# A change to a kernel

A Trainium2 kernel in Tile for eight cores. Each change is traced through the code before it is run; then its result is given, and at the end why.

## The inputs

From the reference program:

~~~python
kernel_name = 'mk_conv_seq_d2_conv_nchw64_d6ac4a'
~~~

The reference program's inputs, by name, type and shape, before any split over the cores:

~~~text
x: bfloat16 [8, 64, 256, 256]
L0_conv_gauss_kernel: bfloat16 [9, 9]
L0_conv_w1: bfloat16 [64, 32]
L0_conv_b1: bfloat16 [32]
L0_conv_w2: bfloat16 [32, 1]
L0_conv_b2: bfloat16 [1]
L1_conv_Ws: bfloat16 [9, 64]
L1_conv_bs: bfloat16 [9]
L1_conv_W1: bfloat16 [12, 64]
L1_conv_b1: bfloat16 [12]
L1_conv_W2: bfloat16 [576, 12]
L1_conv_b2: bfloat16 [576]
L1_conv_std_ch: bfloat16 [576]
L1_conv_Wc: bfloat16 [64, 64, 3, 3]
L1_conv_bc: bfloat16 [64]
~~~

## The kernel

This version passes the check below. Parts that the changes do not touch are left out, as marked.

~~~python
import numpy as np
import ml_dtypes
import concourse.bass as bass
import concourse.tile as tile
from concourse import mybir
from concourse.libnrt import (
    PhysicalAddress,
    get_dma_mask_from_physical,
    logical_to_physical_core_id,
)
BF = mybir.dt.bfloat16
F32 = mybir.dt.float32
ALU = mybir.AluOpType
ACT = mybir.ActivationFunctionType
PSUM = bass.MemoryType.PSUM
C = 64
H = 256
W = 256
HID = 32
# ... lines 20 to 26 stand in the diff
LOW_ON_ACT = (3,)
SLOT_MODE = "ADPDPDPDA"
LOAD_AHEAD = 14
NX, NY = 17, 5
def input_shard_spec():
    return {"x": (("core_a", "core_b", "hbm"), None, None, None)}
# ... lines 33 to 40 left out
def _constants():
# ... lines 42 to 61 left out
    blocks = (p[:, None] // 32 == np.arange(4)[None, :]) * 1.0
    bfc = np.concatenate([ident, ones_row, sw, rb, blocks], axis=1)
    avg = np.zeros((128, 128))
    avg[p[:, None] % 64 == p[None, :] % 64] = 0.5
    fc = np.concatenate([avg, tapmask], axis=1)
    return bfc.astype(ml_dtypes.bfloat16), fc.astype(np.float32)
def kernel(tc: tile.TileContext, ins: dict, outs: list) -> None:
    nc = tc.nc
    V, S, G, PE, SP = nc.vector, nc.scalar, nc.gpsimd, nc.tensor, nc.sync
    x = ins["x"]
    out = outs[0]
    bfc_np, fc_np = _constants()
    bfc_d = nc.inline_tensor(bfc_np, name="bfc")
    fc_d = nc.inline_tensor(fc_np, name="fc")
    td = nc.dram_tensor("td", [23 * 24], BF)
    a_d = [nc.dram_tensor(f"a_d{g}", [2, 16, 512], BF) for g in range(5)]
    rz_d = [nc.dram_tensor(f"rz_d{i}", [2, 2048], BF) for i in range(NBAND)]
    enh_d = nc.dram_tensor("enh_d", [C, H, W], BF)
    land = nc.dram_tensor("land", [7, C, H * W], BF)
    npiece = len(PIECES)
    with tc.tile_pool(name="const", bufs=1) as cp:
        bfc = cp.tile(list(bfc_np.shape), BF, name="bfc")
        fc = cp.tile(list(fc_np.shape), F32, name="fcc")
        ident = bfc[:, 0:128]
        onesw = bfc[:, 128:287]
        sw = bfc[:, 287:411]
        rb = bfc[:, 411 : 411 + 896].rearrange("p (g m)->p g m", g=7)
        blocks = bfc[:, 1307:1311]
        avg = fc[:, 0:128]
        tapmask = fc[:, 128:137]
        stats = cp.tile([128, 4 * NBAND, 6], F32, name="stats")
        xrt = [cp.tile([128, 20, W], BF, name=f"xr{k}") for k in range(2)]
        xfirst = [
            xrt[u // 2][:].rearrange("p r w->p (r w)")[:, 2322 * (u % 2) : 2322 * (u % 2) + 2322]
            .rearrange("p (r w)->p r w", w=258)
            for u in range(EARLY)
        ]
        w = {}
        env = locals()
        env["prepare"] = lambda: _prepare(tc, ins, cp, env)
        _stage_a(tc, ins, cp, env)
        with tc.collective(
            replica_groups=[list(range(8))], shared_outs=[land[:, :, :]], sems=npiece
        ) as cc:
            _stage_b(tc, ins, outs, cp, cc, env)
def _prepare(tc, ins, cp, env):
    nc = tc.nc
    V, G, PE = (_InOrder(tc, e) for e in (nc.vector, nc.gpsimd, nc.tensor))
    tapmask, ident = env["tapmask"], env["ident"]
    w = env["w"]
# ... lines 112 to 117 left out
    ):
        w[name] = cp.tile(shape, dt, name=name)
    G.dma_start(out=w["bsr"][:], in_=bass.AP(ins["L1_conv_bs"], 0, [[0, 128], [1, 9]]))
    G.dma_start(out=w["wcn"][:], in_=ins["L1_conv_Wc"][:, :, :, :].rearrange("o c y x->o (c y x)"))
    G.dma_start(out=w["w1t"][:], in_=ins["L1_conv_W1"][:, :].rearrange("m c->c m"))
    G.dma_start(out=w["b1r"][:], in_=bass.AP(ins["L1_conv_b1"], 0, [[0, 128], [1, 12]]))
    for s in range(2):
        ps = slice(64 * s, 64 * s + 64)
        G.dma_start(out=w["wst"][ps, :], in_=ins["L1_conv_Ws"][:, :].rearrange("k c->c k"))
        G.dma_start(out=w["bcb"][ps, :], in_=ins["L1_conv_bc"][:].unsqueeze(1))
        G.dma_start(
            out=w["w2r"][ps].rearrange("c t m->c (t m)"),
            in_=ins["L1_conv_W2"][:, :].rearrange("(c t) m->c (t m)", t=9),
        )
        G.dma_start(out=w["b2r"][ps, :], in_=ins["L1_conv_b2"][:].rearrange("(c t)->c t", t=9))
        G.dma_start(out=w["sdr"][ps, :], in_=ins["L1_conv_std_ch"][:].rearrange("(c t)->c t", t=9))
    def layout(ptp):
        wst, wm, wsb, bsr, bsm, bsd, bsc, wcn, wc, bct, bcb, twice = (
            w[k] for k in ("wst", "wm", "wsb", "bsr", "bsm", "bsd", "bsc", "wcn", "wc", "bct", "bcb", "twice")
        )
        V.tensor_copy(bct[:], bcb[:])
        V.reduce_sum(wm[:], wst[:], axis=mybir.AxisListType.X)
        V.tensor_scalar(out=wm[:], in0=wm[:], scalar1=1.0 / 9, scalar2=None, op0=ALU.mult)
        V.memset(wsb[:], 0.0)
        for s in range(2):
            ps = slice(64 * s, 64 * s + 64)
            V.tensor_scalar(
                out=wsb[ps, 32 * s : 32 * s + 9], in0=wst[ps, :],
                scalar1=wm[ps, 0:1], scalar2=None, op0=ALU.subtract,
            )
        V.reduce_sum(bsm[:], bsr[:], axis=mybir.AxisListType.X)
        V.tensor_scalar(out=bsm[:], in0=bsm[:], scalar1=1.0 / 9, scalar2=None, op0=ALU.mult)
        V.tensor_scalar(out=bsd[:], in0=bsr[:], scalar1=bsm[:, 0:1], scalar2=None, op0=ALU.subtract)
        V.tensor_tensor(out=bsd[:], in0=bsd[:], in1=tapmask, op=ALU.mult)
        V.reduce_sum(bsc[:], bsd[:], axis=mybir.AxisListType.X)
        V.tensor_copy(twice[0:64, :], ident[0:64, 0:64])
        V.tensor_copy(twice[64:128, :], ident[64:128, 64:128])
        V.memset(wc[:], 0.0)
        wcv = wcn[:].rearrange("o (c t)->o c t", t=9)
        pw = ptp.tile([128, 14, 64], BF, name="pw", tag="pt")
        for t in range(9):
            for s in range(2):
                PE.transpose(
                    pw[64 * s : 64 * s + 64, t, :], wcv[:, :, t], ident[0:64, 0:64], tile_position=(0, 64 * s)
                )
        V.tensor_copy(wc[64:128, 0:3, 0:64], pw[64:128, 3:6, :])
        V.tensor_copy(wc[0:64, 3:6, 64:128], pw[0:64, 3:6, :])
        V.tensor_copy(wc[0:64, 0:3, 0:64], pw[0:64, 0:3, :])
        V.tensor_copy(wc[64:128, 0:3, 64:128], pw[64:128, 0:3, :])
        V.tensor_copy(wc[0:64, 3:6, 0:64], pw[0:64, 6:9, :])
        V.tensor_copy(wc[64:128, 3:6, 64:128], pw[64:128, 6:9, :])
    return layout
def _stage_a(tc, ins, cp, env):
    nc = tc.nc
    V, S, G, PE = (_InOrder(tc, e) for e in (nc.vector, nc.scalar, nc.gpsimd, nc.tensor))
    SP = _InOrder(tc, nc.sync)
    x = ins["x"]
    bfc, fc, ident, onesw, stats = (env[k] for k in ("bfc", "fc", "ident", "onesw", "stats"))
    td, a_d, rz_d, enh_d = (env[k] for k in ("td", "a_d", "rz_d", "enh_d"))
    with (
        tc.tile_pool(name="a1", bufs=1) as p1,
        tc.tile_pool(name="a2", bufs=2) as p2,
        tc.tile_pool(name="pk", bufs=1, space=PSUM) as pk,
        tc.tile_pool(name="pt", bufs=2, space=PSUM) as ptp,
        tc.tile_pool(name="pl", bufs=4, space=PSUM) as plp,
        tc.tile_pool(name="pz", bufs=1, space=PSUM) as pzp,
    ):
        xs = p1.tile([128, 33, 136, 8], BF, name="xs")
        xrt, xfirst = env["xrt"], env["xfirst"]
        def load_x(m, queue):
            xr = xrt[m % 2]
            o = 4 if m == 0 else 0
            n = 20 if m in (0, 7) else 16
            r0 = 16 * m
            for b in range(2):
                lo, hi = r0, r0 + 16
                if m == 0 and b == 1:
                    lo -= 4
                if m == 7 and b == 0:
                    hi += 4
                i0 = o - (r0 - lo)
                queue.dma_start(
                    out=xr[64 * b : 64 * b + 64, i0 : i0 + hi - lo, :],
                    in_=x[0, :, b * 128 + lo : b * 128 + hi, :],
                )
            if m == 0:
                G.memset(xr[0:64, 0:4, :], 0.0)
            if m == 7:
                G.memset(xr[64:128, 16:20, :], 0.0)
            return xr, o, n
# ... lines 208 to 250 stand in the diff
        def strips(m, e):
            xr, o, n = chunks[m]
            d0 = 0 if m == 0 else 16 * m + 4
            v = xr[:, 0:n, 4:252].rearrange("p r (k d)->p k r d", d=8)
            e.tensor_copy(xs[:, 1:32, d0 : d0 + n, :], v)
            e.tensor_copy(xs[:, 0, d0 : d0 + n, 4:8], xr[:, 0:n, 0:4])
            e.tensor_copy(xs[:, 32, d0 : d0 + n, 0:4], xr[:, 0:n, 252:256])
        hss = {}
        def kmap_hidden(g, jj, e=S, early=False):
            m = 2 * g + jj // 4
            xr, o, n = chunks[m]
            hp = (plp if early else pk).tile([128, 512], F32, name="hp", tag="lp" if early else "hp")
            for q in range(2):
                r = o + 4 * (jj % 4) + 2 * q
                PE.matmul(
                    hp[64 * q : 64 * q + 64, :], w1b[:], xr[:, r : r + 2, :],
                    start=True, stop=True, tile_position=(0, 64 * q),
                )
            hs = p2.tile([128, 512], BF, name="hs", bufs=9)
            if e is S:
                S.activation(hs[:], hp[:], ACT.Relu, bias=b1f[:, 0:1], scale=1.0)
            else:
                V.tensor_scalar(
                    out=hs[:], in0=hp[:], scalar1=b1f[:, 0:1], scalar2=0.0, op0=ALU.add, op1=ALU.max
                )
            hss[(g, jj)] = hs
        def kmap_sum(g, jjs):
            ksp = pk.tile([128, 128], F32, name="ksp", tag="hp")
            for jj in jjs:
                hs = hss.pop((g, jj))
                for ch in range(4):
                    off = 110 - 32 * ch - 2 * jj
                    PE.matmul(
                        ksp[:], w2w[:, off : off + 128], hs[:, 128 * ch : 128 * ch + 128],
# ... lines 285 to 287 left out
            S.activation(t0[:], ksp[:], ACT.Relu, bias=b2f[:, 0:1], scale=20.0)
            t1 = p1.tile([128, 128], F32, name="t1")
            S.activation(t1[:], t0[:], ACT.Square, bias=onec[:, 0:1], scale=1.0)
            return t1
        def kmap_out(t1, kg):
            t2 = p1.tile([128, 128], F32, name="t2")
            V.reciprocal(t2[:], t1[:])
            at = p1.tile([128, 128], BF, name="at")
            V.tensor_scalar(out=at[:], in0=t2[:], scalar1=-4.5, scalar2=None, op0=ALU.mult)
            SP.dma_start(
# ... lines 298 to 305 stand in the diff
                    in_=bass.AP(a_d[i // 2 if i < 4 else i // 4 + 1], b * 8192 + (i % 4) * 2048, [[0, 128], [1, 2048]]),
                )
                abs_[(i, b)] = ab
        def exponents(i, b):
            bt = p2.tile([128, 2, 32, 64], BF, name="bt", bufs=5)
            av = abs_.pop((i, b))[:].rearrange("p (r j c)->p j r c", r=8, j=32)
            for side in range(2):
                gv = gm[:, side, :].rearrange("p (r c)->p r c", r=8).unsqueeze(1)
                bv = bt[:, side, :, :].rearrange("p j (r c)->p j r c", r=8)
                V.tensor_tensor(
                    out=bv, in0=av, in1=gv.to_broadcast([128, 32, 8, 8]), op=ALU.mult
                )
            bts[(i, b)] = bt
        def exps(i, b):
            S.activation(bts[(i, b)][:], bts[(i, b)][:], ACT.Exp)
        def sums(i):
            zp = pzp.tile([128, 64], F32, name="zp")
            zps[i] = zp
            for j in range(32):
                for side in range(2):
                    for b in range(2):
                        PE.matmul(
                            zp[64 * b : 64 * b + 64, :], onesw[:, 63 - j : 127 - j],
                            bts[(i, b)][:, side, j, :],
                            start=(j == 0 and side == 0), stop=(j == 31 and side == 1),
                            tile_position=(0, 64 * b),
                        )
        def inverse_sums(i):
            rz = p2.tile([128, 64], BF, name="rz")
            with nc.allow_low_precision("weights are bf16"):
                V.reciprocal(rz[:], zps.pop(i)[:])
            for b in range(2):
                SP.dma_start(
# ... lines 339 to 341 left out
            for b in range(2):
                SP.dma_start(
                    out=rzb[64 * b : 64 * b + 64, :],
                    in_=bass.AP(rz_d[i], 2048 * b, [[0, 64], [1, 2048]]),
# ... lines 346 to 348 left out
        def turn(i, e):
# ... lines 350 to 352 left out
            pt = ptp.tile([128, 7, 128], BF, name="pt")
# ... lines 354 to 359 left out
            if e in ON_ACT:
                S.copy(xts[i][:, k0 : k0 + n, :], pt[:, 0:n, :])
            else:
                V.tensor_copy(xts[i][:, k0 : k0 + n, :], pt[:, 0:n, :])
        def lows(i, cidx):
# ... lines 365 to 367 left out
            for jj in range(8):
                j = 8 * cidx + jj
                for side in range(2):
                    for b in range(2):
                        PE.matmul(
                            lp[64 * b : 64 * b + 64, 64 * jj : 64 * jj + 64],
                            xt[:, j + side, 64 * b : 64 * b + 64],
                            bts[(i, b)][:, side, j, :],
                            start=side == 0, stop=side == 1,
                            tile_position=(0, 64 * b),
                        )
        def take_low(i, cidx):
            if cidx == 0:
                ts[i] = p2.tile([128, 2048], BF, name="t", bufs=2)
            e = S.copy if cidx in LOW_ON_ACT or i == NBAND - 1 else V.tensor_copy
            e(ts[i][:, 512 * cidx : 512 * cidx + 512], lps.pop((i, cidx))[:])
        def divide(i, e=G):
            t = ts[i]
            e.tensor_tensor(out=t[:], in0=t[:], in1=rzbs.pop(i)[:], op=ALU.mult)
        def add_x(i, engines=(G, G)):
            t = ts.pop(i)
# ... lines 389 to 392 left out
            for h, e in enumerate(engines):
                e.tensor_tensor(
# ... lines 395 to 397 left out
                    op=ALU.add,
                )
        def store(i):
            G.dma_start(
                out=enh_d[:, :, :].rearrange("c (b r) w->b c (r w)", b=2)[:, :, 2048 * i : 2048 * i + 2048],
                in_=enhs[i][:].rearrange("p r w->p (r w)"),
            )
        def statistics(i):
            ef = enhs.pop(i)[:].rearrange("p r w->p (r w)")
            for q in range(4):
# ... lines 408 to 436 stand in the diff
            nxt = i + 1 < NBAND
            if i in (1, 2):
                chunks[i + 3] = load_x(i + 3, SP)
            elif i in (5, 7):
                chunks[(i + 7) // 2] = load_x((i + 7) // 2, SP)
# ... lines 442 to 445 left out
            if nxt:
                exps(i + 1, 0)
                exponents(i + 1, 1)
            if kmap is not None:
                kmap_out(kmap, (i + 2) // 4 + 1)
                kmap = None
# ... lines 452 to 467 stand in the diff
            lows(i, 2)
            lows(i, 3)
            for cidx in range(2):
                take_low(i, cidx)
            if nxt:
# ... lines 473 to 478 stand in the diff
                take_low(i, cidx)
            if closes is not None:
# ... lines 481 to 498 stand in the diff
                        SP.dma_start(
# ... lines 500 to 509 stand in the diff
        store(i)
        statistics(i)
def _stage_b(tc, ins, outs, cp, cc, env):
    nc = tc.nc
    V, S, G, PE, SP = nc.vector, nc.scalar, nc.gpsimd, nc.tensor, nc.sync
    bfc, fc, ident, sw, rb, avg, tapmask, stats = (
        env[k] for k in ("bfc", "fc", "ident", "sw", "rb", "avg", "tapmask", "stats")
    )
    enh_d, land, out = env["enh_d"], env["land"], outs[0]
    npiece = env["npiece"]
    with (
        tc.tile_pool(name="b1", bufs=1) as p1,
        tc.tile_pool(name="bf", bufs=16) as pf,
        tc.tile_pool(name="b2", bufs=3) as p2,
    ):
        w = env["w"]
# ... lines 526 to 528 left out
        G, PE, V, S = (_InOrder(tc, e) for e in (nc.gpsimd, nc.tensor, nc.vector, nc.scalar))
# ... lines 530 to 533 left out
        with (
            tc.tile_pool(name="pm", bufs=2, space=PSUM) as pmp,
            tc.tile_pool(name="ps", bufs=1, space=PSUM) as psp,
            tc.tile_pool(name="pf", bufs=2, space=PSUM) as pfp,
        ):
            xbuf = env["xfirst"] + [p1.tile([128, 9, 258], BF, name=f"xu{i}")[:] for i in range(EARLY, NX)]
            ybuf = [p1.tile([128, 5, 258], BF, name=f"y{i}") for i in range(NY)]
            for i in range(EARLY, NX):
                G.memset(xbuf[i][:, :, 0:258:257], 0.0)
            for i in range(NY):
                G.memset(ybuf[i][:, :, 0:258:257], 0.0)
# ... lines 545 to 550 stand in the diff
                last = u == NUNIT - 1
                nr = 3 if last else 9
                xt = xbuf[u % NX]
                xu[u] = xt
                if u < EARLY:
                    return
                if last:
                    G.memset(xt[:, 0:nr, :], 0.0)
                for s in range(2):
                    lo, hi = 8 * u - 2 + s, 8 * u - 2 + s + nr
                    a, b = max(lo, 0), min(hi, H)
                    SP.dma_start(
                        out=xt[64 * s : 64 * s + 64, a - lo : b - lo, 1:257], in_=enh_d[:, a:b, :]
                    )
            def normalise(u, e=V):
                xt = xu[u]
                def norm(ps, r0, r1):
                    e.tensor_scalar(
                        out=xt[ps, r0:r1, 1:257], in0=xt[ps, r0:r1, 1:257],
                        scalar1=rstd[ps, 0:1], scalar2=nb[ps, 0:1], op0=ALU.mult, op1=ALU.add,
                    )
                if u == 0:
                    norm(slice(0, 128), 2, 9)
                    norm(slice(64, 128), 1, 2)
                elif u == NUNIT - 1:
                    norm(slice(0, 128), 0, 1)
                    norm(slice(0, 64), 1, 2)
                else:
                    norm(slice(0, 128), 0, 9)
            def dims(u):
                return (1, 256) if u == NUNIT - 1 else (2, 512)
            def xrows(u, r0, n):
                return xu[u][:, r0 : r0 + 2 * n - 1 : 2, :]
            def filt(u):
                nq, n = dims(u)
                np_ = 64 * nq
                fp = pfp.tile([128, 512], F32, name="fp", tag="fp")
                for q in range(nq):
                    mm(
                        fp[64 * q : 64 * q + 64, 0:n], wsb[:],
                        xrows(u, 4 * q + 1, n // 256)[:, :, 1:257],
                        start=True, stop=True, tile_position=(0, 64 * q),
                    )
                f = pf.tile([128, 512], BF, name="f")
                fs[u] = f
                S.activation(f[0:np_, 0:n], fp[0:np_, 0:n], ACT.Identity, bias=bsc[0:np_, 0:1], scale=1.0)
                sq = p2.tile([128, 512], BF, name="sq", bufs=8)
                S.activation(sq[0:np_, 0:n], fp[0:np_, 0:n], ACT.Square, bias=bsc[0:np_, 0:1], scale=1.0)
                ssq[u] = sq
            def square_sum(us):
                ss = pfp.tile([128, 128], F32, name="ss", tag="fp")
                for ug, u in enumerate(us):
                    nq, n = dims(u)
                    np_ = 64 * nq
                    sq = ssq.pop(u)
                    for c in range(n // 128):
                        end = max(v for v in us if dims(v)[1] > 128 * c)
                        mm(
                            ss[32 * c : 32 * c + 32, :], sw[0:np_, 60 - 4 * ug : 92 - 4 * ug],
                            sq[0:np_, 128 * c : 128 * c + 128],
                            start=ug == 0, stop=u == end, tile_position=(0, 32 * c),
# ... lines 612 to 630 stand in the diff
                nq, n = dims(u)
                np_ = 64 * nq
                rs, ug = sfn_of[u]
# ... lines 634 to 640 stand in the diff
                    return [(u, k, sl) for k, sl in enumerate(SLOTS)]
                return [(u, k, ("1", k)) for k in range(9)]
            pts = {}
            def spread(slot):
                u, k, sl = slot
                nq, n = dims(u)
# ... lines 647 to 656 left out
                else:
                    t = 6 + sl[1] if sl[0] == "S" else sl[1]
                    for q in range(nq):
# ... lines 660 to 662 left out
                    xv = xrows(u, dy, nq * n // 256)[:, :, dx : dx + 256].rearrange("p (q a) w->p q a w", q=nq)
                    n0 = nq
# ... lines 665 to 669 left out
                if mode == "D":
                    V.tensor_tensor(out=pv(pt), in0=pv(mp), in1=xv, op=ALU.mult)
                else:
                    mt = p2.tile([128, 2, 512], BF, name="mt", bufs=5)
                    S.copy(mt[:, 0:n0, 0:n], mp[:, 0:n0, 0:n])
                    if mode == "P":
                        G.tensor_tensor(out=pv(pt), in0=pv(mt), in1=xv, op=ALU.mult)
                    else:
                        return lambda: V.tensor_tensor(out=pv(pt), in0=pv(mt), in1=xv, op=ALU.mult)
            def add_up(slot):
                u, k, sl = slot
                nq, n = dims(u)
# ... lines 682 to 684 left out
                sp, pt = sps[u], pts.pop((u, k))
                if sl[0] == "P":
                    q = sl[2]
                    mine = [j for j in order if SLOTS[j][0] == "S" or SLOTS[j][2] == q]
# ... lines 689 to 691 left out
                else:
                    for q in range(nq):
                        mine = [j for j in order if sl[0] == "1" or SLOTS[j][0] == "S" or SLOTS[j][2] == q]
                        mm(sp[:, q, 0:n], ident, pt[:, q, 0:n], start=k == mine[0], stop=k == mine[-1])
                if k == order[-1]:
                    leaky(u)
            def leaky(u):
                nq, n = dims(u)
                sp = sps.pop(u)
                y = ybuf[u % NY]
                ys[u] = y
# ... lines 703 to 723 stand in the diff
                if u == first[pi] and h == 0 and e == 0:
                    ots[pi] = p2.tile([128, 8, 256], BF, name="ot")
                y = ys[u]
                if e == 0:
                    convs[(u, h)] = pfp.tile([128, 2, 256], F32, name="cp", tag="fp")
                c_ = convs[(u, h)]
                for kx in range(3):
                    mm(
                        c_[:], wc[:, 3 * e + kx, :], y[:, 2 * h + e : 2 * h + e + 2, kx : kx + 256],
                        start=e == 0 and kx == 0, stop=e == 1 and kx == 2,
                    )
                if e == 0:
                    return
                ot = ots[pi]
                a = 4 * (u - first[pi]) + 2 * h
                ct = p2.tile([128, 2, 256], BF, name="ct")
                S.activation(ct[:], c_[:], ACT.Identity, bias=bct[:, 0:1], scale=1.0)
                G.tensor_tensor(
                    out=ot[:, a : a + 2, :], in0=ct[:], in1=xrows(u, 4 * h + 2, 2)[:, :, 1:257], op=ALU.add
# ... lines 743 to 745 left out
            def ship(pi):
                r0, r1 = 8 * first[pi], 8 * first[pi + 1]
                npair = (r1 - r0) // 2
                ot = ots.pop(pi)
                for arm in tc.SwitchCoreId([mybir.EngineType.Pool, mybir.EngineType.SP], n=128):
                    lg = arm.logical
                    r = lg % 8
                    if r == 0:
                        if pi == 0:
                            cc.wait_entry_barrier(synchronizes=[land[:, :, :]])
                        for s in range(2):
                            SP.dma_start(
                                out=out[0, :, r0:r1, :].rearrange("c (a b) w->b c a w", b=2)[s],
                                in_=ot[64 * s : 64 * s + 64, 0:npair, :],
# ... lines 760 to 762 left out
                        SP.dma_start(
# ... lines 764 to 766 left out
                    else:
                        dst = logical_to_physical_core_id(lg - r, arm.node_id_4, trn_type="TRN2")
                        pa = PhysicalAddress.from_phys(dst)
                        cc.remote_dma(
                            land[r - 1, :, W * r0 : W * r1].rearrange("c (a b w)->b c a w", b=2, w=W),
                            ot[:, 0:npair, :].rearrange("p a w->p (a w)"),
# ... lines 773 to 777 left out
            groups, u0 = [], 0
            for g in GROUPS:
                groups.append(list(range(u0, u0 + g)))
                u0 += g
            assert u0 == NUNIT
            for u in range(min(NUNIT, LOAD_AHEAD)):
# ... lines 784 to 789 left out
            V.scalar_tensor_tensor(
                out=m2[:, 1:2], in0=mv[:, 0:1], scalar=mv[:, 0:1], in1=mv[:, 1:2], op0=ALU.mult, op1=ALU.add
# ... lines 792 to 797 left out
            V.scalar_tensor_tensor(
                out=var[:], in0=ms[:, 0:1], scalar=ms[:, 0:1], in1=ms[:, 1:2], op0=ALU.mult, op1=ALU.subtract
            )
            V.tensor_scalar(out=var[:], in0=var[:], scalar1=0.0, scalar2=-1.0, op0=ALU.min, op1=ALU.mult)
            V.tensor_scalar(out=var[:], in0=var[:], scalar1=1e-5, scalar2=None, op0=ALU.add)
            S.activation(var[:], var[:], ACT.Sqrt)
            V.reciprocal(rstd[:], var[:])
            V.scalar_tensor_tensor(
                out=nb[:], in0=ms[:, 0:1], scalar=-1.0, in1=rstd[:], op0=ALU.mult, op1=ALU.mult
            )
            normalise(0)
            filt(0)
            normalise(2, G)
            normalise(3, G)
            pooled = p1.tile([128, 1], F32, name="pooled")
            V.scalar_tensor_tensor(
                out=pooled[:], in0=ms[:, 0:1], scalar=rstd[:, 0:1], in1=nb[:], op0=ALU.mult, op1=ALU.add
            )
            pob = p1.tile([64, 128], BF, name="pob")
            V.tensor_copy(pob[:], pooled[0:64, :].to_broadcast([64, 128]))
            hb = pmp.tile([128, 2, 512], F32, name="mp")
            PE.matmul(hb[:, 0, 0:12], pob[:], w1t[:], start=True, stop=True)
            normalise(1)
            filt(1)
            hv = p1.tile([128, 12], F32, name="hv")
            V.tensor_tensor(out=hv[:], in0=hb[:, 0, 0:12], in1=b1r[:], op=ALU.add)
            V.tensor_scalar(out=hv[:], in0=hv[:], scalar1=0.0, scalar2=None, op0=ALU.max)
            pr = p1.tile([128, 9, 12], F32, name="pr")
            V.tensor_tensor(out=pr[:], in0=w2r[:], in1=hv[:].unsqueeze(1).to_broadcast([128, 9, 12]), op=ALU.mult)
            cf = p1.tile([128, 9], F32, name="cf")
            V.reduce_sum(cf[:], pr[:], axis=X_)
            V.tensor_tensor(out=cf[:], in0=cf[:], in1=b2r[:], op=ALU.add)
            cm = p1.tile([128, 1], F32, name="cm")
            V.reduce_sum(cm[:], cf[:], axis=X_)
            V.tensor_scalar(out=cm[:], in0=cm[:], scalar1=1.0 / 9, scalar2=None, op0=ALU.mult)
            V.tensor_scalar(out=cf[:], in0=cf[:], scalar1=cm[:, 0:1], scalar2=None, op0=ALU.subtract)
            c2 = p1.tile([128, 9], F32, name="c2")
            V.tensor_tensor(out=c2[:], in0=cf[:], in1=cf[:], op=ALU.mult)
# ... lines 836 to 841 stand in the diff
                out=cf[:], in0=cf[:], scalar=cv[:, 0:1], in1=sdr[:], op0=ALU.mult, op1=ALU.mult
            )
            cq = p1.tile([128, 4, 32], BF, name="cq")
            V.tensor_copy(cq[:, :, 0:9], cf[:].unsqueeze(1).to_broadcast([128, 4, 9]))
            ctq = pmp.tile([128, 2048], BF, name="ctq", tag="mp")
            PE.transpose(ctq[:, 0:128], cq[:].rearrange("p a t->p (a t)"), ident)
            ce = p1.tile([128, 2, 2, 32], BF, name="ce")
            G.memset(ce[:], 0.0)
# ... lines 850 to 855 stand in the diff
                out=mselp[:].rearrange("p d (e c)->p d e c", e=2),
                in0=ctq[:, 0:128].rearrange("p (e c)->p e c", e=2).unsqueeze(1).to_broadcast([128, 3, 2, 64]),
                in1=tapmask[:, 0:6].rearrange("p (e d)->p d e", d=3).unsqueeze(3).to_broadcast([128, 3, 2, 64]),
                op=ALU.mult,
# ... lines 860 to 869 stand in the diff
                )
# ... lines 871 to 876 stand in the diff
                    load(u + LOAD_AHEAD)
                gi = group_of[u]
                g = groups[gi]
                todo, closes = [], False
                if gi + 1 < len(groups):
                    nx = groups[gi + 1]
                    k = u - g[0] + 1
                    goal = nx[0] + (len(nx) if k >= len(g) - 1 else -(-len(nx) * k // (len(g) - 1)))
# ... lines 885 to 892 stand in the diff
                    work.append((1, lambda: scale_filters(u + 1)))
                work += [(1, lambda v=v: filt(v)) for v in todo]
                if closes:
                    work.append((len(nx), lambda: square_sum(nx)))
                if later:
                    work.append((1, lambda: scale_filters(u + 1)))
                convs_ = [(3, lambda it=(u - 2, h, e): conv(*it)) for h in range(2) for e in range(2) if u >= 2]
                while convs_ or work:
                    if convs_:
                        queue.append(convs_.pop(0))
                    if work:
                        queue.append(work.pop(0))
            def take(batches_left):
                goal = sum(wt for wt, _ in queue) / max(1, batches_left)
                got = 0
                while queue and got + queue[0][0] / 2 <= goal + 0.01:
                    wt, f = queue.pop(0)
                    got += wt
                    f()
            def drain():
                while queue:
                    queue.pop(0)[1]()
            allslots = [s for u in range(NUNIT) for s in slots_of(u)]
            batches = [allslots[i : i + 2] for i in range(0, len(allslots), 2)]
            due = {}
            for b, batch in enumerate(batches):
                for u, k, _ in batch:
                    due[(u, k)] = b + (2 if SLOT_MODE[k] == "P" else 1)
            orders = {u: sorted(range(9), key=lambda k: (due[(u, k)], k)) for u in range(NUNIT)}
            started = -1
            waiting = []
            for b, batch in enumerate(batches):
                products = []
                for slot in batch:
# ... lines 927 to 936 stand in the diff
                ready = [w for w in waiting if w[0] <= b]
                waiting = [w for w in waiting if w[0] > b]
                older = min((w[1][0] for w in ready), default=0)
                for w in ready:
                    if w[1][0] == older:
                        add_up(w[1])
                take((9 * (u + 1) - 2 * b) // 2)
                for w in ready:
                    if w[1][0] != older:
# ... lines 946 to 951 stand in the diff
                    conv(NUNIT - 2, h, e)
~~~

## The check

Each version is built for the chip and then run in the instruction-level simulator with its race detector on. The run must end, and the outputs must be finite and agree with the reference within bounds. A version can fail by a data race, a semaphore race, a deadlock, NaN or inf, wrong values, a read of memory that it has not written, or a refusal by the build. The simulator fills memory that was never written with NaN and refuses most reads of bytes that still belong to an earlier tile. Tile gives a tile its slot at its first write; tiles of one tag take their slots in the order in which the code first writes them, while other ready work may be reordered; a deadlock over slots is found when the kernel is built. The race detector takes semaphore waits and drains, with what follows from them, as order. Queue order serves between TensorE's matmuls and transposes, except in the row-tile case below; on another engine it does not order a compute instruction's write after an earlier compute instruction's read, whatever the distance. It also counts as data races, when nothing orders them, two engines on one PSUM bank and 32-partition quadrant, reads included; two matmuls from different row tiles of one tiling mode into one bank and quadrant; and two Pool instructions in which different Q7 cores both read or both write the same 16 partitions, the cores being counted from each operand's start partition. A wait on an engine's compute instruction covers its earlier compute instructions. Most reads of SBUF or PSUM bytes last written under another tensor's name are refused, padding included.

## Change 1, to the kernel above

~~~diff
--- before.py
+++ after.py
@@ -20,7 +20,7 @@
 STD_SPATIAL = 1.4142135623730951 / 3
 NBAND = 16
 NUNIT = 33
-GROUPS = [4, 4, 6, 6, 6, 7]
+GROUPS = [2, 2, 4, 6, 6, 6, 7]
 PIECES = [2] * 14 + [1] * 4
 EARLY = 4
 ON_ACT = (1, 3, 4)
@@ -208,43 +208,36 @@
         warm = p1.tile([128, 1], F32, name="warm")
         G.memset(warm[:], 0.0)
         S.activation(warm[:], warm[:], ACT.Exp)
+        w1s = p1.tile([128, 32], BF, name="w1s")
+        b1t = p1.tile([128, 1], BF, name="b1t")
+        w2s = p1.tile([128, 1], BF, name="w2s")
+        b2t = p1.tile([128, 1], BF, name="b2t")
+        S.dma_start(out=w1s[:], in_=bass.AP(ins["L0_conv_w1"], 0, [[0, 2], [32, 64], [1, 32]]))
+        S.dma_start(out=b1t[:], in_=bass.AP(ins["L0_conv_b1"], 0, [[0, 4], [1, 32], [1, 1]]))
         chunks = {0: load_x(0, SP)}
+        S.dma_start(out=w2s[:], in_=bass.AP(ins["L0_conv_w2"], 0, [[0, 4], [1, 32], [1, 1]]))
+        S.dma_start(out=b2t[:], in_=bass.AP(ins["L0_conv_b2"], 0, [[0, 128], [1, 1]]))
+        chunks[1] = load_x(1, SP)
         tt = p1.tile([23, 24], BF, name="tt")
         V.memset(tt[:], 1e30)
         G.dma_start(out=tt[7:16, 7:16], in_=ins["L0_conv_gauss_kernel"][:, :])
         G.dma_start(out=td[:].rearrange("(a b)->a b", a=23), in_=tt[:])
+        S.dma_start(out=bfc[:], in_=env["bfc_d"][:, :])
+        gw = p1.tile([128, 192], BF, name="gw")
+        G.dma_start(out=gw[:, 0:184], in_=bass.AP(td, 0, [[24, 16], [1, 8], [1, 184]]))
+        G.dma_start(out=fc[:], in_=env["fc_d"][:, :])
         w1b = p1.tile([128, 64], BF, name="w1b")
         V.memset(w1b[:], 0.0)
         w2w = p1.tile([128, 238], BF, name="w2w")
         V.memset(w2w[:], 0.0)
-        b1t = p1.tile([128, 1], BF, name="b1t")
-        b2t = p1.tile([128, 1], BF, name="b2t")
+        onec = p1.tile([128, 1], F32, name="onec")
+        V.memset(onec[:], 1.0)
         for b in range(2):
-            S.dma_start(out=w1b[64 * b : 64 * b + 64, 32 * b : 32 * b + 32], in_=ins["L0_conv_w1"][:, :])
-        S.dma_start(out=b1t[:], in_=bass.AP(ins["L0_conv_b1"], 0, [[0, 4], [1, 32], [1, 1]]))
-        for g in range(4):
-            q, b = g // 2, g % 2
-            S.dma_start(
-                out=w2w[32 * g : 32 * g + 32, 110 + 16 * b + q : 111 + 16 * b + q],
-                in_=ins["L0_conv_w2"][:, :],
-            )
-        S.dma_start(out=b2t[:], in_=bass.AP(ins["L0_conv_b2"], 0, [[0, 128], [1, 1]]))
-        chunks[1] = load_x(1, S)
-        SP.dma_start(out=bfc[:], in_=env["bfc_d"][:, :])
-        grev = p1.tile([128, 2, 64], BF, name="grev")
-        for r in range(8):
-            for side, queue in enumerate((G, SP)):
-                queue.dma_start(
-                    out=grev[:, side, 8 * r : 8 * r + 8],
-                    in_=bass.AP(td, 24 * r + 8 * side, [[24, 16], [1, 8], [1, 8]]),
-                )
-        S.dma_start(out=fc[:], in_=env["fc_d"][:, :])
+            ps = slice(64 * b, 64 * b + 64)
+            V.tensor_copy(w1b[ps, 32 * b : 32 * b + 32], w1s[ps, :])
         b1f = p1.tile([128, 1], F32, name="b1f")
         V.tensor_copy(b1f[:], b1t[:])
         b2f = p1.tile([128, 1], F32, name="b2f")
-        V.tensor_scalar(out=b2f[:], in0=b2t[:], scalar1=20.0, scalar2=None, op0=ALU.mult)
-        onec = p1.tile([128, 1], F32, name="onec")
-        V.memset(onec[:], 1.0)
         gm = p1.tile([128, 2, 64], BF, name="gm")
         G.memset(xs[:, 0, :, 0:4], 0.0)
         G.memset(xs[:, 32, :, 4:8], 0.0)
@@ -298,8 +291,8 @@
                 out=a_d[kg][:, :, :].rearrange("b j (h n)->h (b j) n", h=4), in_=at[:]
             )
         bts, zps, rzbs, abs_, xts, lps, ts, enhs = ({} for _ in range(8))
-        def load_a(i):
-            for b in range(2):
+        def load_a(i, halves=(0, 1)):
+            for b in halves:
                 ab = p2.tile([128, 2048], BF, name="ab", bufs=3)
                 SP.dma_start(
                     out=ab[:],
@@ -408,29 +401,41 @@
                 V.bn_stats(stats[:, 4 * i + q, :], ef[:, 512 * q : 512 * q + 512])
         for jj in range(4):
             kmap_hidden(0, jj, e=(S, V)[jj % 2], early=True)
+        for g in range(4):
+            q, b = g // 2, g % 2
+            ps, col = slice(32 * g, 32 * g + 32), 110 + 16 * b + q
+            V.tensor_copy(w2w[ps, col : col + 1], w2s[ps, :])
+        V.tensor_scalar(out=b2f[:], in0=b2t[:], scalar1=20.0, scalar2=None, op0=ALU.mult)
         kmap_out(kmap_sum(0, range(4)), 0)
         load_a(0)
         for jj in range(4, 8):
             kmap_hidden(0, jj, early=True)
         strips(0, V)
-        V.tensor_copy(gm[:], grev[:, :, ::-1])
+        gv = gw[:].rearrange("p (r c)->p r c", c=24)
+        for side in range(2):
+            V.tensor_copy(
+                gm[:, side, :].rearrange("p (r c)->p r c", c=8),
+                gv[:, :, 8 * side : 8 * side + 8][:, ::-1, ::-1],
+            )
         kmap_out(kmap_sum(0, range(4, 8)), 1)
+        load_a(1, (0,))
         chunks[2] = load_x(2, SP)
-        load_a(1)
+        load_a(1, (1,))
         layout = env["prepare"]()
         for e in range(5):
             turn(0, e)
         for b in range(2):
             exponents(0, b)
             exps(0, b)
+        exponents(1, 0)
         strips(1, V)
         chunks[3] = load_x(3, SP)
         for jj in range(4):
             kmap_hidden(1, jj, e=V, early=True)
-        exponents(1, 0)
         strips(2, G)
         strips(3, G)
         sums(0)
+        layout(ptp)
         items = [(1, jj) for jj in range(4, 8)] + [(g, jj) for g in (2, 3) for jj in range(8)]
         kmap = None
         for i in range(NBAND):
@@ -452,16 +457,19 @@
             if i + 2 < NBAND:
                 load_a(i + 2)
             closes = None
-            for it in items[:2]:
-                kmap_hidden(*it)
-                if it[1] == 7:
-                    closes = it[0]
-            del items[:2]
+            def hide():
+                nonlocal closes
+                if items:
+                    it = items.pop(0)
+                    kmap_hidden(*it)
+                    if it[1] == 7:
+                        closes = it[0]
             if nxt:
                 turn(i + 1, 0)
                 turn(i + 1, 1)
             lows(i, 0)
             lows(i, 1)
+            hide()
             if nxt:
                 turn(i + 1, 2)
             inverse_sums(i)
@@ -473,6 +481,8 @@
                 exps(i + 1, 1)
                 turn(i + 1, 3)
                 turn(i + 1, 4)
+            if i < 10:
+                hide()
             if i + 2 < NBAND:
                 exponents(i + 2, 0)
             for cidx in range(2, 4):
@@ -481,18 +491,16 @@
                 kmap = kmap_sum(closes, range(8))
             if nxt and i > 1:
                 statistics(i - 2)
-            if i == 1:
-                layout(ptp)
             if nxt:
                 sums(i + 1)
             if i in (4, 6, 8, 10):
                 strips(i // 2 + 2, G)
-            if i == 12:
+            if i == 10:
                 for u in range(EARLY):
                     G.memset(xfirst[u][:, :, 0:258:257], 0.0)
                 G.memset(xfirst[0][:, 0:2, :], 0.0)
-            if i == 13:
-                for u in range(EARLY):
+            if i in (11, 12):
+                for u in (2 * i - 22, 2 * i - 21):
                     for s in range(2):
                         lo, hi = 8 * u - 2 + s, 8 * u + 7 + s
                         a = max(lo, 0)
@@ -500,10 +508,10 @@
                             out=xfirst[u][64 * s : 64 * s + 64, a - lo : hi - lo, 1:257], in_=enh_d[:, a:hi, :]
                         )
         i = NBAND - 1
+        statistics(i - 2)
         divide(i - 1, V)
         add_x(i - 1, (G, V))
         store(i - 1)
-        statistics(i - 2)
         statistics(i - 1)
         divide(i, V)
         add_x(i, (V, V))
@@ -545,6 +553,10 @@
             first = np.cumsum([0] + PIECES).tolist()
             piece_of = {u: pi for pi in range(npiece) for u in range(first[pi], first[pi + 1])}
             xu, fs, sfn_of, ys, ots, sps, ssq = {}, {}, {}, {}, {}, {}, {}
+            on_vector = []
+            def vector_step(n=1):
+                for _ in range(min(n, len(on_vector))):
+                    on_vector.pop(0)()
             def mm(*a, **k):
                 return PE.matmul(*a, **k)
             def load(u):
@@ -612,19 +624,23 @@
                         )
                 sd = p1.tile([128, 128], F32, name="sd")
                 S.activation(sd[:], ss[:], ACT.Sqrt)
-                V.tensor_scalar(
-                    out=sd[:], in0=sd[:], scalar1=1.0 / STD_SPATIAL, scalar2=1e-10 / STD_SPATIAL,
-                    op0=ALU.mult, op1=ALU.add,
-                )
                 rc = p1.tile([128, 128], BF, name="rc")
-                with nc.allow_low_precision("bf16 filters"):
-                    V.reciprocal(rc[:], sd[:])
                 rs = p2.tile([128, 512], BF, name="rs", bufs=2)
-                V.tensor_tensor(
-                    out=rs[:].rearrange("p (b n)->p b n", b=4),
-                    in0=rc[:].unsqueeze(1).to_broadcast([128, 4, 128]),
-                    in1=env["blocks"].unsqueeze(2).to_broadcast([128, 4, 128]), op=ALU.mult,
-                )
+                def inverse():
+                    V.tensor_scalar(
+                        out=sd[:], in0=sd[:], scalar1=1.0 / STD_SPATIAL, scalar2=1e-10 / STD_SPATIAL,
+                        op0=ALU.mult, op1=ALU.add,
+                    )
+                    with nc.allow_low_precision("bf16 filters"):
+                        V.reciprocal(rc[:], sd[:])
+                def spread_out():
+                    V.tensor_tensor(
+                        out=rs[:].rearrange("p (b n)->p b n", b=4),
+                        in0=rc[:].unsqueeze(1).to_broadcast([128, 4, 128]),
+                        in1=env["blocks"].unsqueeze(2).to_broadcast([128, 4, 128]), op=ALU.mult,
+                    )
+                on_vector.append(inverse)
+                on_vector.append(spread_out)
                 for v in us:
                     sfn_of[v] = (rs, v - us[0])
             def scale_filters(u):
@@ -634,7 +650,11 @@
                 rp = pfp.tile([128, 512], F32, name="rp", tag="fp")
                 mm(rp[:, 0:n], rb[:, ug, :], rs[:, 0:n], start=True, stop=True)
                 f = fs[u]
-                V.tensor_tensor(out=f[0:np_, 0:n], in0=f[0:np_, 0:n], in1=rp[0:np_, 0:n], op=ALU.mult)
+                on_vector.append(
+                    lambda: V.tensor_tensor(
+                        out=f[0:np_, 0:n], in0=f[0:np_, 0:n], in1=rp[0:np_, 0:n], op=ALU.mult
+                    )
+                )
             SLOTS = [("P", 0, 0), ("P", 0, 1), ("P", 1, 0), ("P", 1, 1), ("P", 2, 0), ("P", 2, 1), ("S", 0), ("S", 1), ("S", 2)]
             def slots_of(u):
                 if u < NUNIT - 1:
@@ -703,21 +723,24 @@
                 sb = p2.tile([128, 2, 512], BF, name="sb", bufs=2)
                 S.copy(sb[:, 0:nq, 0:n], sp[:, 0:nq, 0:n])
                 lk = p2.tile([128, 2, 512], BF, name="lk", bufs=2)
-                V.tensor_scalar(
-                    out=lk[:, 0:nq, 0:n], in0=sb[:, 0:nq, 0:n], scalar1=0.1, scalar2=None, op0=ALU.mult
-                )
                 npair = 4 if nq == 2 else 1
-                V.tensor_tensor(
-                    out=y[:, 0:npair, 1:257],
-                    in0=sb[:, 0:nq, 0:n].rearrange("p q (a w)->p (q a) w", w=256),
-                    in1=lk[:, 0:nq, 0:n].rearrange("p q (a w)->p (q a) w", w=256), op=ALU.max,
-                )
-                if u == 0:
-                    V.memset(y[0:64, 0, :], 0.0)
-                if u == NUNIT - 1:
-                    V.memset(y[64:128, 0, :], 0.0)
-                if u > 0:
-                    V.tensor_copy(ys[u - 1][:, 4, :], y[:, 0, :])
+                before = ys.get(u - 1)
+                def rest():
+                    V.tensor_scalar(
+                        out=lk[:, 0:nq, 0:n], in0=sb[:, 0:nq, 0:n], scalar1=0.1, scalar2=None, op0=ALU.mult
+                    )
+                    V.tensor_tensor(
+                        out=y[:, 0:npair, 1:257],
+                        in0=sb[:, 0:nq, 0:n].rearrange("p q (a w)->p (q a) w", w=256),
+                        in1=lk[:, 0:nq, 0:n].rearrange("p q (a w)->p (q a) w", w=256), op=ALU.max,
+                    )
+                    if u == 0:
+                        V.memset(y[0:64, 0, :], 0.0)
+                    if u == NUNIT - 1:
+                        V.memset(y[64:128, 0, :], 0.0)
+                    if u > 0:
+                        V.tensor_copy(before[:, 4, :], y[:, 0, :])
+                on_vector.append(rest)
             convs = {}
             def conv(u, h, e):
                 pi = piece_of[u]
@@ -836,6 +859,9 @@
             cv = p1.tile([128, 1], F32, name="cv")
             V.reduce_sum(cv[:], c2[:], axis=X_)
             S.activation(cv[:], cv[:], ACT.Sqrt, scale=1.0 / 8)
+            square_sum(groups[0])
+            vector_step(2)
+            scale_filters(0)
             V.tensor_scalar(out=cv[:], in0=cv[:], scalar1=1e-10, scalar2=None, op0=ALU.add)
             V.reciprocal(cv[:], cv[:])
             V.scalar_tensor_tensor(
@@ -850,6 +876,7 @@
             for s in range(2):
                 ps = slice(64 * s, 64 * s + 64)
                 V.tensor_copy(ce[ps, :, s, 0:9], cf[ps, :].unsqueeze(1).to_broadcast([64, 2, 9]))
+            vector_step()
             ctp = pmp.tile([128, 2048], BF, name="ctp", tag="mp")
             PE.transpose(ctp[:, 0:128], ce[:].rearrange("p q s t->p (q s t)"), ident)
             V.tensor_tensor(
@@ -860,10 +887,6 @@
             )
             cts = p1.tile([128, 128], BF, name="cts")
             V.tensor_copy(cts[:], ctp[:, 0:128])
-            for u in groups[0][2:]:
-                filt(u)
-            square_sum(groups[0])
-            scale_filters(0)
             for t in (6, 7, 8, 0, 1, 2, 3, 4, 5):
                 G.tensor_scalar(
                     out=msel[:, t, :], in0=cts[:], scalar1=tapmask[:, t : t + 1], scalar2=None, op0=ALU.mult
@@ -871,6 +894,7 @@
             queue = []
             group_of = {u: gi for gi, g in enumerate(groups) for u in g}
             nfilt = len(groups[0])
+            nnorm = EARLY
             def window(u):
                 nonlocal nfilt
                 if u + LOAD_AHEAD < NUNIT:
@@ -885,8 +909,10 @@
                     todo = list(range(nfilt, max(goal, nfilt)))
                     nfilt = max(goal, nfilt)
                     closes = bool(todo) and nfilt == nx[0] + len(nx)
-                for v in todo:
-                    normalise(v)
+                nonlocal nnorm
+                for v in range(nnorm, min(nnorm + 2, u + 10, NUNIT)):
+                    on_vector.append(lambda v=v: normalise(v))
+                    nnorm = v + 1
                 later = u + 1 < NUNIT and sfn_of.get(u + 1) is None
                 work = []
                 if u + 1 < NUNIT and not later:
@@ -927,10 +953,12 @@
                     u = slot[0]
                     if u > started:
                         drain()
+                        vector_step(len(on_vector))
                         started = u
                         window(u)
                     products.append(spread(slot))
                     waiting.append((due[slot[:2]], slot))
+                vector_step(1 if len(on_vector) < 4 else 2)
                 for product in products:
                     if product is not None:
                         product()
@@ -946,6 +974,7 @@
                         add_up(w[1])
             for w in waiting:
                 add_up(w[1])
+            vector_step(len(on_vector))
             drain()
             for h in range(2):
                 for e in range(2):
~~~

### Trace

1. Diff inventory.
 - `GROUPS` becomes `[2, 2, 4, 6, 6, 6, 7]`.
 - Stage A setup: new tiles `w1s`, `w2s`, `gw`; broadcast DMAs; `w1b`, `w2w`, `gm` now built by V copies; queues swapped.
 - `load_a` gains `halves`; `exponents(1, 0)` and `layout(ptp)` move; `hide()` replaces the two-item loop; the `xfirst` memsets and loads move to i = 10, 11, 12.
 - `on_vector` and `vector_step` are new. The V work of `square_sum` (`sd`, `rc`, `rs`), `scale_filters` (reads `rp`, tag `fp`), `leaky` (`lk`, `y`) and `normalise` is deferred.
 - The preamble calls `square_sum` and `scale_filters(0)` earlier; `nnorm` is new; the batch loop calls `vector_step` once after the spreads and flushes at a unit start.

2. `gw` is read through DRAM. The largest `td` element is 24·15 + 7 + 183 = 550, below 552. Columns 184–191 of `gw` are unwritten, but the view at r = 7, side = 1 ends at 168 + 16 = 184, so they are not read. Reversing r and c separately equals the old reversal of 64. `w1s` has 2·64 = 128 partitions, `w2s` 4·32 = 128. The copies into `w2w` start at partitions 0, 32, 64, 96 on both sides. No fault here.

3. `hide()`: 20 items remain, and i = 0..9 consumes two each. Item 7 of a group is always the second of a pair (4 items for g = 1, then 8 and 8), so `closes` is set before `if closes is not None`. `nonlocal` binds inside `_stage_a`. Loads at i = 11 cover u = 0, 1 and at i = 12 u = 2, 3; the highest row is below 8·3 + 8 = 32, stored bands long before. `strips(7, G)` precedes the `xfirst` memsets at i = 10 on G. This closes.

4. Group sum: 2+2+4+6+6+6+7 = 33 = `NUNIT`. Is every unit normalised before `filt`? Windows 0–4 append pairs 4,5; 6,7; 8,9; 10,11; 12,13, and window 5 on appends u + 9. Window 2 filters 4..7 (normalised in windows 0, 1, flushed). Window 4 filters 8, 9 (window 2). Window 8 filters 14, 15 (windows 5, 6). Window 24 filters 32 (window 23). All are in time.

5. Is `rs` written before `rb @ rs`? A later group closes at the next-to-last unit of the group before it, and the following unit starts with `drain()` and `vector_step(len(on_vector))`. In window 0 `square_sum([2, 3])` is queued; `scale_filters(2)` comes from window 1. This closes too.

6. Deferred `rp` reads. `rp`, filter `fp`, `ss` and conv `cp` all share tag `fp` with `bufs=2`. Formerly the V read of `rp` followed its matmul at once; now it waits in `on_vector`. Can both slots be held while V is queued on something behind PE? Call that read R.

7. Unit 0: window leaves [norm4, norm5]. b = 0 pops norm4 and the take (goal 5/4) runs `scale_filters(1)`. b = 1 pops norm5 and filters 2 (goal 4/3). b = 2 pops R and filters 3. There are no convs, so one slot always turns over. Unit 1 has only `scale_filters(2)`. The preamble has no new `fp` tile between `scale_filters(0)` and its `vector_step()`. No block so far.

8. Unit 2 starts at slot 18, b = 9, after a flush. `nnorm` is 8, so on_vector = [norm8, norm9]. `todo` = 4..7 since len(g) = 2 makes k = 1 reach `len(g) - 1`. `sfn_of[3]` exists, so the queue is: conv(0,0,0) 3, scale_filters(3) 1, conv(0,0,1) 3, filt4 1, conv(0,1,0) 3, filt5 1, conv(0,1,1) 3, filt6 1, filt7 1, square_sum 4. The sum is 21.

9. b = 9: `vector_step(1)` pops norm8. Slots k = 6, 7, 8 of unit 1 (batches 7, 8, 8; modes P, D, A) are due at 9. They are `older`, so `leaky(1)` runs before the take and appends `rest`. take(4): goal 5.25. conv(0,0,0): 1.5 fits, got 3. scale_filters(3): 3.5 fits, got 4. conv(0,0,1): 5.5 > 5.26, stop. on_vector = [norm9, rest, R]. Conv holds one `fp` slot (X), `rp` the other (Y).

10. b = 10: length 3 is below 4, so one pop: norm9. take(3): goal 17/3 = 5.67. conv(0,0,1) runs (got 3) and S empties X. filt4 runs (3.5 fits, got 4) in X, emptied by S. conv(0,1,0): 4 + 1.5 = 5.5 ≤ 5.68, runs, got 7, and opens its accumulation in X. filt5: 7.5, stop. on_vector = [rest, R].

11. b = 11: one pop: `rest`. on_vector = [R]. take(2): remaining 1+3+1+1+4 = 10, goal 5. filt5: 0.5 fits and is emitted. X is held by conv(0,1,0), which is read only after conv(0,1,1), emitted next. Y is held by `rp` until R. So filt5's matmul waits for R. conv(0,1,1) (got 4) and filt6 (4.5, got 5) follow; filt7 at 5.5 stops.

12. b = 12: slots 24, 25 are k = 6 (P) and k = 7 (D). `spread` for k = 7 puts its `mp` matmuls on PE and then `V.tensor_tensor(out=pv(pt), in0=pv(mp), in1=xv, op=ALU.mult)` on V. Only after both spreads does `vector_step(1)` emit R. On V the order is therefore D product, R. On PE it is filt5, conv(0,1,1), filt6, `mp` of k = 7.

13. The cycle: the D product needs its `mp` matmul; that is behind filt5 on PE; filt5 needs Y; Y needs R; R is behind the D product on V. Could the scheduler put R first? `G, PE, V, S = (_InOrder(tc, e) ...)` wraps both engines in this stage. Its body is left out; the name and its use say emission order is kept. Nor can PE take the `mp` matmul ahead under the same wrapper. The Trainium skill's page on TensorE also says matmuls start and complete in program order.

14. Could conv(0,1,0) take some third slot? `pfp` has `bufs=2` and all four kinds name tag `fp`, with first writes in code order, so no. Could the flush help? It comes at slot 27 in b = 13, after the blocked product. Could R be popped sooner? That would need two pops in b = 9, 10 or 11, but the lengths there are 2, 3 and 2, all under 4.

15. The rest, briefly. Is row 4 of `y` for conv(0,1,1) written in time? `rest` of unit 1 is emitted at b = 11 ahead of it. `sq` needs at most 7 of 8 buffers, `f` looks ahead 8 of 16, and `rs` has two groups live in two slots. In later odd or even units with a single `normalise`, R is second or first in line and usually precedes the second conv half, so unit 2 is the first meeting.

16. Weighing: no earlier data or space fault was found. The slot cycle in unit 2 holds for every schedule that keeps the in-order chains, and slot deadlocks are found when the kernel is built. The forecast is a deadlock over the `fp` PSUM slots; what remains uncertain is the unseen body of `_InOrder`.

Verdict before the run: it deadlocks (chance of passing: 7 in 100).

### Result

The version deadlocked.

~~~text
concourse.bass_interp.DeadlockException: Deadlock detected!
Tile fp_6496 (needed by I-6497, InstMatmult from kernel.py::39) is waiting for a slot of tag 'fp' (without tag= or offset=, a tile's tag is its name) of pool 'pf' (bufs=2); all of that tag's slots are held by cp_6475, rp_6442.
If the tiles on a line above must be live at the same time, raise bufs= for their tag or give some of them another tag.
Core 0, ins I-6498, InstMatmult from kernel.py::39 deadlocked waiting for instruction I-6497, InstMatmult from kernel.py::39 to start in instruction I-6498
Core 0, ins I-6500, InstActivation from kernel.py::39 deadlocked waiting for instruction I-6498, InstMatmult from kernel.py::39 to complete in instruction I-6500
Core 0, ins I-6507, InstActivation from kernel.py::39 deadlocked waiting for instruction I-6505, InstMatmult from /o
~~~

## Trying a fix

Step 13 found this cycle. The waiting `fp_6496` is filt5's tile, `cp_6475` is the open conv(0,1,0) and `rp_6442` awaits the deferred read R. Only `scale_filters` defers an `fp` release, so the fix emits R with its matmul; more pops per batch would depend on batch goals.

~~~diff
--- before.py
+++ after.py
@@ -651,9 +651,5 @@
                 mm(rp[:, 0:n], rb[:, ug, :], rs[:, 0:n], start=True, stop=True)
                 f = fs[u]
-                on_vector.append(
-                    lambda: V.tensor_tensor(
-                        out=f[0:np_, 0:n], in0=f[0:np_, 0:n], in1=rp[0:np_, 0:n], op=ALU.mult
-                    )
-                )
+                V.tensor_tensor(out=f[0:np_, 0:n], in0=f[0:np_, 0:n], in1=rp[0:np_, 0:n], op=ALU.mult)
             SLOTS = [("P", 0, 0), ("P", 0, 1), ("P", 1, 0), ("P", 1, 1), ("P", 2, 0), ("P", 2, 1), ("S", 0), ("S", 1), ("S", 2)]
             def slots_of(u):
~~~

The `rp` slot is now released ahead of any later D product, so one `fp` slot turns over beside an open conv. `rs` is flushed before each queued `scale_filters`, and `vector_step(2)` writes it in the preamble. Shorter `on_vector` lists may change when two steps are popped, but `rest` still precedes conv(u - 2, 1, 1). Races elsewhere in the large change, hidden by the build failure, are the main risk. Chance of passing: 83 in 100.

The patched version passed the check.

The run confirms that issuing R directly behind its matmul clears the deadlock, with no hidden race or value fault appearing; the patched version was not run on a chip. The patch cures the fault and restores the old place of R, so later work on V again stands behind R until the `rp` matmul is done. It gives up one part of the change, the deferral of the filter product; the other deferred V steps stay. The lone `vector_step()` after the `ce` copies now finds an empty list.

## Why change 1 failed

The deciding rule is two slots of one tag, granted in code order: the count stands in `bufs=2`, the order in the text of the check. A slot is free only once its last reader has run, and that reader must not be issued on an in-order engine behind work that waits for the slot. Before the change `scale_filters` issued the V read of `rp` directly after its matmul, so no D product could come between them.

On a chip. The build stops while the instructions are being ordered, so no program exists and nothing reaches a chip.

The trace in hindsight. Steps 6 to 13 reached the real cause; step 11 decided it, with step 13 closing the cycle. The recount gives the same queue sum of 21, goals 5.25, 17/3 and 5, and the same pops.

Step 13 rested on the left-out body of `_InOrder`. The deadlock agrees with in-order issue, and so does the pass of the patched version, which moves only R. Step 15's "usually precedes the second conv half" for later units was a guess; neither run tests it, since the failing version stopped at the first deadlock and the patched version no longer defers R.

To carry over. When a change defers the read that frees a slot, replay the batches and find the tile that needs that slot. The read may come later in the code than that tile, but on its in-order engine it must not stand behind work that waits for the tile, directly or through another in-order queue.
